# A change to a kernel

A Trainium2 kernel in raw Bass. Each change is traced through the code before it is run; then its result is given, and at the end why.

## The inputs

From the reference program:

~~~python
kernel_name = 'mk_flamingo_gated_d2_seqx_r4_f86d08'
~~~

The reference program's inputs, by name, type and shape:

~~~text
x: float32 [16, 100, 256]
ctx_768: float32 [16, 361, 192]
g_xattn: float32 [2]
g_ffn: float32 [2]
L0_xattn_Wq: float32 [256, 256]
L0_xattn_bq: float32 [256]
L0_xattn_Wk: float32 [192, 256]
L0_xattn_bk: float32 [256]
L0_xattn_Wv: float32 [192, 256]
L0_xattn_bv: float32 [256]
L0_xattn_W1: float32 [256, 512]
L0_xattn_b1: float32 [512]
L0_xattn_W2: float32 [512, 256]
L0_xattn_b2: float32 [256]
L0_ffn_Wq: float32 [256, 512]
L0_ffn_bq: float32 [512]
L0_ffn_bn_gamma: float32 [64]
L0_ffn_bn_beta: float32 [64]
L0_ffn_sub_key0: float32 [32, 32]
L0_ffn_sub_key1: float32 [32, 32]
L0_ffn_expert_down: float32 [256, 256]
L0_ffn_expert_up: float32 [256, 256]
L1_xattn_Wq: float32 [256, 512]
L1_xattn_Wk: float32 [192, 512]
L1_xattn_Wv: float32 [192, 512]
L1_xattn_Wo: float32 [512, 256]
L1_xattn_bo: float32 [256]
L1_ffn_w1: float32 [8, 256, 1024]
L1_ffn_w2: float32 [8, 1024, 256]
~~~

## The kernel

This version passes the check below. Parts that the changes do not touch are left out, as marked.

~~~python
from contextlib import ExitStack
import concourse.bass as bass
from concourse import mybir
F32 = mybir.dt.float32
BF16 = mybir.dt.bfloat16
F32R = mybir.dt.float32r
ALU = mybir.AluOpType
ACT = mybir.ActivationFunctionType
AX = mybir.AxisListType
B, S, D = 16, 100, 256
M, DC = 361, 192
DT = DC - 128
# ... lines 13 to 19 left out
TOP, NKEY, NEXP = 4, 32, 256
# ... lines 21 to 23 left out
def program(nc, x, ctxT, g_xattn, g_ffn, Wq0, bq0, Wk0, bk0, Wv0, bv0, W1, b1, W2, b2, Wqf, bqf, gamma, beta,
            key0, key1, downT, up, Wq1, Wk1, Wv1, Wo1, bo1, w1T, w2, out):
    with ExitStack() as stack:
# ... lines 27 to 31 left out
        def bank(n, *dims, parts=128, dt=F32):
            size = 1
            for d in dims:
                size *= d
            ap = psum[0:parts, n, 0:size] if dt == F32 else psum[0:parts, n, :].bitcast(dt)[:, 0:size]
            if len(dims) == 1:
                return ap
            names = " ".join("abc"[:len(dims)])
            return ap.rearrange(f"p ({names}) -> p {names}", **{n: d for n, d in zip("abc", dims)})
# ... lines 41 to 60 left out
        hidden = sb("hidden", [S, B, NEXP])
        qall = sb("qall", [128, 4, B * S])
        qstat = sb("qstat", [128, 4, B, 6])
        prod = sb("prod", [128, 2, D])
# ... lines 65 to 75 left out
        downs = sb1("downs", [128, 2, NEXP])
# ... lines 77 to 81 left out
        v0 = sb1("v0", [128, 3, H0, 32])
# ... lines 83 to 88 left out
        ring_free = [sem(f"ring_free{i}") for i in range(4)]
# ... lines 90 to 92 left out
        tail_full = sem("tail_full"); tail_free = sem("tail_free")
# ... lines 94 to 98 left out
        ctx_hi = sem("ctx_hi"); ctx_lo = sem("ctx_lo"); ctx_mix = sem("ctx_mix")
        biased = sem("biased"); parts_hi = sem("parts_hi"); parts_ready = sem("parts_ready")
        rden_ready = sem("rden_ready"); qstat_done = sem("qstat_done"); mul_done = sem("mul_done")
        def need(eng, s, value):
# ... lines 103 to 112 stand in the diff
            order = RING if not isinstance(b, int) or b < B - 1 else [n for n in RING if n not in NEXT]
            i = order.index(name)
            return i % 4, b * (len(RING) // 4) + i // 4 + 1
        def stb(name, b):
# ... lines 117 to 123 stand in the diff
                step(i * 2 + 1, 1, True, True, True)
                step(i * 2 + 2, 0, True, True, True)
            step(B - 1, 1, True, True, False)
            step(B, 0, False, True, False)
# ... lines 128 to 136 left out
        def split_mix(dve, n, hi, mix):
            dve.wait_ge(hi, 2 * n + 2)
            nc.vector.scalar_tensor_tensor(cparts[:, 2, :], cparts[:, 3, :].bitcast(F32), negupper[:], ctx[:, 1, :], ALU.mult,
                                           ALU.add).then_inc(mix, 1)
# ... lines 141 to 145 left out
        with nc.Block() as block:
            @block.sync
            def _(sp):
# ... lines 149 to 170 left out
                sp.dma_start(downs[:], downT.rearrange("(k p) n -> p k n", p=128)).then_inc(loaded, 16)
# ... lines 172 to 177 left out
                def load_stacks(b, p):
                    bk, n = ring("k1", b - 1)
                    sp.wait_ge(ring_free[bk], n + 1)
# ... lines 181 to 209 left out
            def _(pool):
# ... lines 211 to 238 left out
                for i in range(2):
                    nc.gpsimd.tensor_tensor(quads[:, i, :], quads[:, i, :], quads[:, i + 2, :], ALU.add).then_inc(halves, 1)
                pool.wait_ge(halves, 2)
                nc.gpsimd.tensor_tensor(pairmask[:], quads[:, 0, :], quads[:, 1, :], ALU.add).then_inc(halves, 1)
# ... lines 243 to 248 left out
                nc.gpsimd.tensor_scalar(gb2[:], b2b[:], tgate[0:S, 0:1], None, ALU.mult).then_inc(consts_ready, 1)
                nc.gpsimd.tensor_scalar(gbo[:], bo1b[:], tgate[0:S, 1:2], None, ALU.mult).then_inc(consts_ready, 1)
                nc.gpsimd.tensor_scalar(bv0m[:], bv0b[:], lastmask[:], None, ALU.mult).then_inc(consts_ready, 1)
                pool.wait_ge(consts_ready, 6)
                def root1(b):
                    pool.wait_ge(ln1_var, b + 1)
                    nc.gpsimd.tensor_tensor(vare[:, 0, :], mv[:, 0, 1:2], eps[:], ALU.add).then_inc(ln1_eps, 1)
                    pool.wait_ge(ln1_eps, b + 1)
                    nc.gpsimd.tensor_tensor(rstd[:, 0, :], vare[:, 0, :], half[0:S, :], ALU.pow).then_inc(ln1_rstd, 1)
                def bias_residual(b):
                    pool.wait_ge(xl1_ready, b + 1)
                    nc.gpsimd.tensor_tensor(xs[:, b, :], xs[:, b, :], gb2[:], ALU.add).then_inc(biased, 1)
                def mask_queries(b):
                    bk, n = ring("q", b - 1)
                    pool.wait_ge(ring_free[bk], n + 1)
                    nc.gpsimd.tensor_tensor(
                        qm[:], qT[:].unsqueeze(2).broadcast_to([128, 2, 2, S]),
                        pairmask[:].unsqueeze(1).unsqueeze(3).broadcast_to([128, 2, 2, S]), ALU.mult).then_inc(q_masked, 1)
                    pool.wait_ge(q_hi, b + 1)
                    nc.gpsimd.tensor_tensor(qlo[:], qm[:], qhi[:].bitcast(F32), ALU.subtract).then_inc(q_lo, 1)
                def step(b, p, attn, after, more):
# ... lines 270 to 272 left out
                    if after:
                        t = b - 1
                        pool.wait_ge(ln2_var, t + 1)
                        nc.gpsimd.tensor_tensor(vare[:, 1, :], mv[:, 1, 1:2], eps[:], ALU.add).then_inc(ln2_eps, 1)
# ... lines 277 to 287 left out
            def _(act):
# ... lines 289 to 294 left out
                def drain_tail(name, b, dst, src, func=ACT.Copy):
                    act.wait_ge(tail_full, tail(name, b) + 1)
                    nc.scalar.activation(dst, src, func).then_inc(tail_free, 1)
# ... lines 298 to 301 left out
                def drain_xT(b):
                    bk, n = ring("xT", b - 1)
                    act.wait_ge(ring_full[bk], n + 1)
                    nc.scalar.activation(xT[:], bank(bk, 2, S), ACT.Copy).then_inc(ring_free[bk], 1)
                def round_queries(b):
                    act.wait_ge(q_masked, b + 1)
                    nc.scalar.activation(qhi[:], qm[:], ACT.Identity).then_inc(q_hi, 1)
                def step(b, p, attn, after, more):
                    t = b - 1
                    if after:
                        drain_tail("oT", t, oT[:, 0:2, :], bank(7, 2, S))
                    if more:
                        bk, n = ring("v2", b)
                        act.wait_ge(ring_full[bk], n + 1)
                        split_hi(act, b + 1, ctx_loaded, ctx_hi)
# ... lines 317 to 338 stand in the diff
                for c in range(2):
                    round_keys(0, c)
                drain_xT(0)
                round_queries(0)
                steps(act, step)
            @block.vector
            def _(dve):
# ... lines 346 to 362 left out
                def norm_apply(b, k, rstd_sem, ready):
                    dve.wait_ge(rstd_sem, b + 1)
                    nc.vector.tensor_scalar(xl[:, k, :], xs[:, b, :], mv[:, k, 0:1], rstd[:, k, :], ALU.subtract,
                                            ALU.mult).then_inc(ready, 1)
                def key_remainder(b, c):
                    bk, n = ring(f"k{c}", b - 1)
                    dve.wait_ge(k_hi, 2 * b + c + 1)
                    nc.vector.scalar_tensor_tensor(klo[:, c, :], bank(bk, MP), bk0s[:, c:c + 1], khi[:, c, :].bitcast(F32),
                                                   ALU.add, ALU.subtract).then_inc(ring_free[bk], 1)
                def bias_queries(b):
                    bk, n = ring("q", b - 1)
                    dve.wait_ge(ring_full[bk], n + 1)
                    nc.vector.tensor_tensor(qT[:], bank(bk, 2, S), bq0s[:].unsqueeze(2).broadcast_to([128, 2, S]),
                                            ALU.add).then_inc(ring_free[bk], 1)
                def step(b, p, attn, after, more):
                    t = b - 1
                    def drain_values(mc):
                        bk, n = ring(f"v{mc}", b)
                        dve.wait_ge(ring_full[bk], n + 1)
                        src = bank(bk, H0, D0)
                        if mc < 2:
                            nc.vector.tensor_tensor(v0[:, mc, :, 0:D0], src, bv0b[:].rearrange("p (h d) -> p h d", h=H0),
                                                    ALU.add).then_inc(ring_free[bk], 1)
                        else:
                            nc.vector.scalar_tensor_tensor(v0[:, mc, :, 0:D0], src, lastmask[:],
                                                           bv0m[:].rearrange("p (h d) -> p h d", h=H0), ALU.mult,
                                                           ALU.add).then_inc(ring_free[bk], 1)
                    def maxima(i):
                        bk, n = ring(f"s{i}", b)
# ... lines 392 to 399 stand in the diff
                        nc.vector.tensor_tensor(parts[:, c, 32:40], mx[:, 8 * c:8 * c + 8], parts[:, c, 0:8],
                                                ALU.subtract).then_inc(parts_ready, 1)
                    def spread(c):
                        dve.wait_ge(tail_full, tail(f"m{c}", t) + 1)
                        nc.vector.tensor_tensor(mxb[:, c, :, :],
                                                bank(7, S, parts=96, dt=BF16).unsqueeze(1).broadcast_to([96, 8, S]),
                                                partmask[:].unsqueeze(2).broadcast_to([96, 8, S]), ALU.mult).then_inc(tail_free, 1)
                    if attn:
                        drain_values(0)
                    if after:
                        dve.wait_ge(tail_full, tail("nat", t) + 1)
                        nat = bank(7, H0, 32, parts=S)
                        nc.vector.reciprocal(rden[:], nat[:, :, D0]).then_inc(rden_ready, 1)
                        dve.wait_ge(rden_ready, t + 1)
                        nc.vector.tensor_tensor(o[:, 0:D].rearrange("p (h d) -> p h d", h=H0), nat[:, :, 0:D0],
                                                rden[:].unsqueeze(2).broadcast_to([S, H0, D0]), ALU.mult).then_inc(tail_free, 1)
# ... lines 416 to 420 left out
                    if after:
                        dve.wait_ge(tail_full, tail("h", t) + 1)
                        nc.vector.tensor_tensor(h[:], bank(7, HID, parts=S), b1b[:], ALU.add).then_inc(tail_free, 1)
# ... lines 424 to 426 left out
                    if attn:
                        bk, n = ring("prod", b)
                        dve.wait_ge(ring_full[bk], n + 1)
                        if isinstance(b, int) and b == 0:
                            nc.vector.tensor_copy(prod[:], bank(bk, 2, D)).then_inc(ring_free[bk], 1)
                        else:
                            nc.vector.tensor_tensor(prod[:], bank(bk, 2, D), prod[:], ALU.add).then_inc(ring_free[bk], 1)
                    if attn:
                        for i in range(4):
                            maxima(i)
                    if after:
                        dve.wait_ge(tail_full, tail("y", t) + 1)
                        dve.wait_ge(biased, t + 1)
                        nc.vector.scalar_tensor_tensor(xs[:, t, :], bank(7, D, parts=S), tgate[0:S, 0:1], xs[:, t, :],
                                                       ALU.mult, ALU.add).then_inc(tail_free, 1)
                        dve.wait_ge(tail_free, tail("y", t) + 1)
                        norm(t, 1, ln2_stat, ln2_var, ln2_rstd, xl2_ready)
                    if attn:
                        maxima(4)
                        maxima(5)
                    if after:
# ... lines 448 to 458 stand in the diff
                        maxima(8)
                        maxima(9)
                    if after:
                        dve.wait_ge(tail_full, tail("qf", t) + 1)
# ... lines 463 to 474 stand in the diff
                    if after:
                        dve.wait_ge(tail_free, tail("qf", t) + 1)
                        carry()
                        for c in range(4):
                            nc.vector.bn_stats(qstat[:, c, t, :], qall[:, c, bass.ts(t, S)]).then_inc(qstat_done, 1)
                split_mix(dve, 0, ctx_hi, ctx_mix)
                norm(0, 0, ln1_stat, ln1_var, ln1_rstd, xl1_ready)
                norm_apply(0, 0, ln1_rstd, xl1_ready)
                for c in range(2):
                    key_remainder(0, c)
                bias_queries(0)
                steps(dve, step)
            @block.tensor
            def _(pe):
# ... lines 489 to 504 left out
                def transpose_x(b):
                    bk, n = ring("xT", b - 1)
                    need(pe, ring_free[bk], n)
                    pe.wait_ge(xl1_ready, b + 1)
                    for k in range(2):
                        last = nc.tensor.transpose(bank(bk, 2, S)[:, k, :], xl[:, 0, 128 * k:128 * k + 128], ident[0:S, 0:S])
                    last.then_inc(ring_full[bk], 1)
                def queries(b):
                    xbk, xn = ring("xT", b - 1)
                    bk, n = ring("q", b - 1)
                    need(pe, ring_free[bk], n)
                    pe.wait_ge(ring_free[xbk], xn + 1)
                    for mo in range(2):
                        for k in range(2):
                            last = nc.tensor.matmul(bank(bk, 2, S)[:, mo, :], wq0[:, k, 128 * mo:128 * mo + 128], xT[:, k, :],
                                                    start=k == 0, stop=k == 1)
                    last.then_inc(ring_full[bk], 1)
                def step(b, p, attn, after, more):
                    t = b - 1
                    def open_tail(name):
                        need(pe, tail_free, tail(name, t))
                    def scores(*heads):
                        for i in heads:
                            bk, n = ring(f"s{i}", b)
                            need(pe, ring_free[bk], n)
                            c, hd = divmod(i, 8)
                            nc.tensor.matmul(bank(bk, MP, parts=S), qstack[:, p, c, hd // 2, hd % 2, :], kstack[:, p, c, hd // 2, :],
                                             start=True, stop=True).then_inc(ring_full[bk], 1)
                    def put_parts(c):
                        open_tail(f"m{c}")
                        pe.wait_ge(parts_ready, 2 * b + c + 1)
                        nc.tensor.transpose(bank(7, S, parts=96, dt=BF16), parts[:, c, :], identb[0:S, 0:S]).then_inc(tail_full, 1)
                    def tscores(i):
                        g, mc = divmod(i, 3)
                        c = g // 2
                        hs = slice(4 * (g % 2), 4 * (g % 2) + 4)
                        if mc == 0 and g % 2 == 0:
                            pe.wait_ge(tail_free, tail(f"m{c}", t) + 1)
                        k, n = stb(f"t{i}", b)
                        need(pe, st_free[k], n)
                        dst = bank(4 + k, 4 * S)
                        nc.tensor.matmul(dst, negones[:], mxb[:, c, hs, :].rearrange("p h s -> p (h s)"), start=True, stop=False)
                        for a in range(2):
                            q = 2 * (g % 2) + a
                            last = nc.tensor.matmul(dst[:, 2 * S * a:2 * S * a + 2 * S], kstack[:, p, c, q, chunk[mc]],
                                                    qstack[:, p, c, q, :, :].rearrange("p a s -> p (a s)"), start=False, stop=a == 1)
                        last.then_inc(st_full[k], 1)
                    def values(i):
                        g, mc = divmod(i, 3)
                        if i == 0:
                            need(pe, o_free, b)
                        k, n = stb(f"t{i}", b)
                        pe.wait_ge(st_free[k], n + 1)
                        for j in range(4):
                            last = nc.tensor.matmul(psum[32 * j:32 * j + 32, 6, g * S:(g + 1) * S], v0[:, mc, 4 * g + j, :],
                                                    prob[:, g % 2, mc, j, :], start=mc == 0, stop=mc == 2)
                        if i == 11:
                            last.then_inc(o_full, 1)
# ... lines 563 to 566 left out
                    if after:
# ... lines 568 to 571 left out
                        last.then_inc(tail_full, 1)
# ... lines 573 to 575 left out
                    if after:
# ... lines 577 to 579 left out
                        last.then_inc(tail_full, 1)
# ... lines 581 to 592 left out
                    if after:
# ... lines 594 to 596 left out
                        last.then_inc(tail_full, 1)
                    if attn:
                        expert_product(1)
                    if after:
                        open_tail("hT")
                        for k in range(4):
                            last = nc.tensor.transpose(bank(7, 4, S)[:, k, :], h[:, 128 * k:128 * k + 128], ident[0:S, 0:S])
                        last.then_inc(tail_full, 1)
                    if attn:
                        pe.wait_ge(kstack_loaded, 12 * 16 * (b + 1))
                        pe.wait_ge(qstack_loaded, 12 * 16 * (b + 1))
                        scores(0, 1, 2, 3)
                    if after:
                        open_tail("y")
                        for k in range(4):
# ... lines 612 to 618 stand in the diff
                        pe.wait_ge(xl2_ready, t + 1)
                        open_tail("x2T")
                        for k in range(2):
                            last = nc.tensor.transpose(bank(7, 2, S)[:, k, :], xl[:, 1, 128 * k:128 * k + 128], ident[0:S, 0:S])
                        last.then_inc(tail_full, 1)
# ... lines 624 to 629 stand in the diff
                        for mo in range(4):
                            for k in range(2):
                                last = nc.tensor.matmul(bank(7, 4, S)[:, mo, :], wqf[:, k, 128 * mo:128 * mo + 128], xT2[:, k, :],
# ... lines 633 to 662 stand in the diff
                    keys(0, c)
                transpose_x(0)
                queries(0)
                steps(pe, step)
# ... lines 667 to 670 left out
        keyd = sb("keyd", [128, 128]); keyT = sb("keyT", [128, 128])
# ... lines 672 to 676 left out
        with nc.Block() as block:
# ... lines 678 to 683 left out
            def _(act):
                nc.scalar.activation(hidden[:], hidden[:], ACT.Gelu).then_inc(gelu_done, 1)
# ... lines 686 to 695 left out
            def _(pool):
# ... lines 697 to 699 left out
                nc.gpsimd.tensor_scalar(varq[:], varq[:], EPS, None, ALU.add).then_inc(rstdq_eps, 1)
# ... lines 701 to 703 left out
            def _(dve):
# ... lines 705 to 724 left out
                for i in range(4):
                    q = slice(32 * i, 32 * i + 32)
                    nc.vector.tensor_scalar(keyd[q, q], keys[q, :], keyr[q, :], None, ALU.mult).then_inc(keyd_ready, 1)
# ... lines 728 to 736 left out
        qn = sb("qn", [128, 4, S]); qsq = sb("qsq", [128, 4, S]); n2s = sb("n2s", [S, 16]); rn = sb("rn", [S, 16])
# ... lines 738 to 740 left out
        prb = sb("prb", [S, 8, 2, NKEY]); outer = sb("outer", [S, 8, NEXP]); wt = sb("wt", [S, NEXP]); beyond = sb("beyond", [S, 1])
        gw = sb("gw", [S, NEXP]); gT = sb("gT", [128, 2, S])
        ctx3_loaded = sem("ctx3_loaded"); ctx3_hi = sem("ctx3_hi"); ctx3_lo = sem("ctx3_lo"); ctx3_mix = sem("ctx3_mix")
# ... lines 744 to 747 left out
        f_full = sem("f_full"); f_free = sem("f_free"); r_full = sem("r_full"); r_free = sem("r_free")
        ln3_stat = sem("ln3_stat"); ln3_var = sem("ln3_var"); ln3_eps = sem("ln3_eps"); ln3_rstd = sem("ln3_rstd"); xl3_ready = sem("xl3_ready")
        ln4_stat = sem("ln4_stat"); ln4_var = sem("ln4_var"); ln4_eps = sem("ln4_eps"); ln4_rstd = sem("ln4_rstd"); xl4_ready = sem("xl4_ready")
        biased3 = sem("biased3"); rden1_ready = sem("rden1_ready")
        qn_ready = sem("qn_ready"); qsq_ready = sem("qsq_ready"); rn_ready = sem("rn_ready"); expo_ready = sem("expo_ready")
        top_ready = sem("top_ready"); floor_set = sem("floor_set"); marked_ready = sem("marked_ready"); kept_ready = sem("kept_ready")
        den_ready = sem("den_ready"); rdn_ready = sem("rdn_ready"); prb_ready = sem("prb_ready"); outer_ready = sem("outer_ready")
# ... lines 755 to 761 stand in the diff
            if not isinstance(b, int):
                return 7 + 5 * b + F3.index(name)
            uses = [(s, n) for s in range(-2, B) for n in F3 if (s < B - 2 if n in ("n2", "sc") else -1 <= s < B - 1)]
            return uses.index((b, name))
        def r3(name, t):
            return t * len(R3) + R3.index(name)
        def steps(eng, step):
# ... lines 769 to 771 left out
            with eng.Fori(1, B - 2) as b:
                step(b, True, True, True, True)
            step(B - 2, True, True, True, False)
            step(B - 1, True, True, False, False)
            step(B, False, True, False, False)
        with nc.Block() as block:
            @block.sync
            def _(sp):
# ... lines 780 to 783 left out
                def next_context(b):
                    sp.wait_ge(ctx3_lo, b)
                    sp.wait_ge(ctx3_mix, b)
# ... lines 787 to 793 left out
                sp.wait_ge(stored, 16 * B)
            @block.gpsimd
            def _(pool):
                nc.gpsimd.memset(score[:], FILL).then_inc(filled, 1)
                def root(b, k, var, eps_added, ready):
                    pool.wait_ge(var, b + 1)
                    nc.gpsimd.tensor_tensor(vare[:, k, :], mv[:, k, 1:2], eps[:], ALU.add).then_inc(eps_added, 1)
                    pool.wait_ge(eps_added, b + 1)
                    nc.gpsimd.tensor_tensor(rstd[:, k, :], vare[:, k, :], half[0:S, :], ALU.pow).then_inc(ready, 1)
                def step(b, attn, after, mix, choose):
                    t, m, f = b - 1, b + 1, b + 2
                    if choose:
                        pool.wait_ge(qn_ready, f + 1)
                        nc.gpsimd.tensor_tensor(qsq[:], qn[:], qn[:], ALU.mult).then_inc(qsq_ready, 1)
# ... lines 808 to 822 stand in the diff
                    if mix:
                        split_lo(pool, b + 1, ctx3_hi, ctx3_lo)
                        root(m, 0, ln3_var, ln3_eps, ln3_rstd)
                steps(pool, step)
            @block.scalar
            def _(act):
# ... lines 829 to 832 left out
                def step(b, attn, after, mix, choose):
                    t, m, f = b - 1, b + 1, b + 2
                    if choose:
                        nc.scalar.activation(qn[:], qall[:, :, bass.ts(f, S)], ACT.Identity, scale=qscale[:],
# ... lines 837 to 840 left out
                    if after:
                        act.wait_ge(r_full, r3("oT", t) + 1)
                        nc.scalar.activation(oT[:], bank(7, 4, S), ACT.Copy).then_inc(r_free, 1)
                    if attn:
                        for c in range(2, 4):
                            drain(f"k{c}", b, kT1[:, c, :], lambda k: bank(k, M))
                        for mc in range(2):
                            drain(f"v{mc}", b, v1[:, mc, :, :], lambda k: bank(k, H1, D1), ACT.Identity)
                        drain("v2", b, v1[:, 2, :, :], lambda k: bank(k, H1, D1), ACT.Identity, scale=lastmask[:])
                    if mix:
                        split_hi(act, b + 1, ctx3_loaded, ctx3_hi)
                    def exponentials(*heads):
                        for h in heads:
                            if attn:
                                k, n = a3(f"s{h}", b)
                                act.wait_ge(negmax_ready, H1 * b + h + 1)
                                nc.scalar.activation(p1[:, h, :], bank(k, M, parts=S), ACT.Exp, bias=negmax[:, h:h + 1],
                                                     accum_out=den1[:, h:h + 1]).then_inc(a_free[k], 1)
                    def drain_transposed(*heads):
                        for h in heads:
# ... lines 861 to 875 stand in the diff
                    if mix:
                        act.wait_ge(f_full, f3("x3T", b) + 1)
                        nc.scalar.activation(xT[:], bank(6, 2, S), ACT.Copy).then_inc(f_free, 1)
                    drain_transposed(6, 7)
                    if choose:
                        act.wait_ge(f_free, f3("sc", b) + 1)
# ... lines 882 to 884 left out
            def _(dve):
# ... lines 886 to 894 left out
                def norm_apply(b, k, rstd_sem, ready):
                    dve.wait_ge(rstd_sem, b + 1)
                    nc.vector.tensor_scalar(xl[:, k, :], xs[:, b, :], mv[:, k, 0:1], rstd[:, k, :], ALU.subtract,
                                            ALU.mult).then_inc(ready, 1)
                def step(b, attn, after, mix, choose):
                    t, m, f = b - 1, b + 1, b + 2
                    if after:
# ... lines 902 to 904 left out
                        nc.vector.tensor_tensor(o[:].rearrange("p (h d) -> p h d", h=H1), bank(5, H1, D1, parts=S),
                                                rden1[:].unsqueeze(2).broadcast_to([S, H1, D1]), ALU.mult).then_inc(pv_free, 1)
                    if mix:
                        dve.wait_ge(marked_ready, 16 * m + 16)
                        dve.wait_ge(expo_ready, m + 1)
                        nc.vector.scalar_tensor_tensor(kept[:], marked[:, :, 0:NKEY], TAKEN / 2, expo[:], ALU.is_ge,
                                                       ALU.mult).then_inc(kept_ready, 1)
# ... lines 912 to 916 left out
                        nc.vector.tensor_tensor(prb[:].rearrange("p h s k -> p (h s) k"), kept[:], rdn[:].unsqueeze(2).broadcast_to([S, 16, NKEY]),
                                                ALU.mult).then_inc(prb_ready, 1)
                        dve.wait_ge(prb_ready, m + 1)
                    if attn:
                        k, n = a3("q", b)
                        dve.wait_ge(a_full[k], n + 1)
                        nc.vector.tensor_tensor(qz1[:], bank(k, 4, S).unsqueeze(2).broadcast_to([128, 4, 2, S]),
                                                headmask1[:].unsqueeze(1).unsqueeze(3).broadcast_to([128, 4, 2, S]),
                                                ALU.mult).then_inc(a_free[k], 1)
                    if mix:
                        nc.vector.tensor_tensor(outer[:].rearrange("p h (i j) -> p h i j", i=8),
                                                prb[:, :, 0, 0:8].unsqueeze(3).broadcast_to([S, 8, 8, NKEY]),
                                                prb[:, :, 1, :].unsqueeze(2).broadcast_to([S, 8, 8, NKEY]), ALU.mult).then_inc(outer_ready, 1)
                        nc.vector.reduce_sum(beyond[:], prb[:, :, 0, 8:NKEY], AX.XY).then_inc(beyond_ready, 1)
                    if after:
                        dve.wait_ge(r_full, r3("y", t) + 1)
                        dve.wait_ge(biased3, t + 1)
                        nc.vector.scalar_tensor_tensor(xs[:, t, :], bank(7, D, parts=S), tgate[0:S, 1:2], xs[:, t, :], ALU.mult,
# ... lines 935 to 951 stand in the diff
                                k, n = a3(f"s{i}", b)
# ... lines 953 to 983 stand in the diff
                        for g in range(16):
                            nc.vector.max(top8[:, g, :], score[:, g, :]).then_inc(top_ready, 1)
                        dve.wait_ge(top_ready, 16 * f + 16)
# ... lines 987 to 993 left out
            def _(pe):
                def step(b, attn, after, mix, choose):
# ... lines 996 to 1006 left out
                    def transposed(h):
                        if attn:
                            need(pe, t_free, H1 * b + h)
                            k, n = a3(f"s{h}", b)
                            pe.wait_ge(a_free[k], n + 1)
                            for mc in range(3):
                                last = nc.tensor.transpose(bank(4, 3, S)[:, mc, :], p1[:, h, chunk[mc]], ident[0:S, 0:S])
                            last.then_inc(t_full, 1)
                    def attend(h):
                        if attn:
                            if h == 0:
                                need(pe, pv_free, b)
                            pe.wait_ge(t_free, H1 * b + h + 1)
                            for mc in range(3):
                                last = nc.tensor.matmul(bank(5, H1, D1, parts=S)[:, h, :], pT1[:, h, mc, :], v1[:, mc, h, :],
                                                        start=mc == 0, stop=mc == 2)
                            if h == H1 - 1:
                                last.then_inc(pv_full, 1)
                    def scores(h):
                        if attn:
                            k, n = a3(f"s{h}", b)
                            need(pe, a_free[k], n)
                            nc.tensor.matmul(bank(k, M, parts=S), qz1[:, h // 2, h % 2, :], kT1[:, h // 2, :], start=True,
                                             stop=True).then_inc(a_full[k], 1)
                    if attn:
                        pe.wait_ge(ctx3_lo, b + 1)
                        pe.wait_ge(ctx3_mix, b + 1)
# ... lines 1034 to 1041 left out
                    if attn:
                        k, n = a3("q", b)
                        need(pe, a_free[k], n)
                        pe.wait_ge(f_free, f3("x3T", b - 1) + 1)
# ... lines 1046 to 1052 left out
                    if after:
                        need(pe, r_free, r3("y", t))
                        for k in range(4):
                            last = nc.tensor.matmul(bank(7, D, parts=S), oT[:, k, :], wo1[:, k, :], start=k == 0, stop=k == 3)
                        last.then_inc(r_full, 1)
                    if choose:
                        need(pe, f_free, f3("n2", b))
                        pe.wait_ge(qsq_ready, f + 1)
                        for c in range(4):
                            last = nc.tensor.matmul(bank(6, 4, 4, parts=S)[:, c, :], qsq[:, c, :], ones4[:], start=True, stop=True)
                        last.then_inc(f_full, 1)
                    if attn:
                        values_of(0)
                        values_of(1)
# ... lines 1067 to 1106 stand in the diff
                    attend(2)
                    scores(6)
                    transposed(4)
                    attend(3)
                    scores(7)
                    transposed(5)
                    attend(4)
                    if mix:
                        pe.wait_ge(xl3_ready, m + 1)
# ... lines 1116 to 1121 stand in the diff
                    transposed(7)
                    attend(6)
                    attend(7)
                steps(pe, step)
# ... lines 1126 to 1151 left out
~~~

## The check

Each version is built for the chip and then run in the instruction-level simulator with its race detector on. The run must end, and the outputs must be finite and agree with the reference within bounds. A version can fail by a data race, a semaphore race, a deadlock, NaN or inf, wrong values, a read of memory that it has not written, or a refusal by the build. The simulator fills memory that was never written with NaN and refuses most reads of bytes that still belong to an earlier tile.

## Change 1, to the kernel above

~~~diff
--- before.py
+++ after.py
@@ -103,10 +103,10 @@
             if not isinstance(value, int) or value > 0:
                 eng.wait_ge(s, value)
         NEXT = ["k0", "k1", "xT", "q"]
-        RING = ["v0", "v1", "v2", "prod", "s0", "s1", "s2", "s3", "s4", "s5", "s6", "s7", "k0", "k1", "s8", "s9", "s10", "s11",
-                "xT", "s12", "q", "s13", "s14", "s15"]
+        RING = ["v0", "v1", "v2", "prod", "s0", "s1", "s2", "s3", "s4", "s5", "xT", "s6", "q", "s7", "k0", "k1", "s8", "s9", "s10",
+                "s11", "s12", "s13", "s14", "s15"]
         ST = [f"t{i}" for i in range(12)]
-        TAIL = ["nat", "oT", "h", "hT", "y", "x2T", "qf", "down", "m0", "m1"]
+        TAIL = ["nat", "oT", "h", "hT", "y", "x2T", "m0", "qf", "down", "m1"]
         def ring(name, b):
             if isinstance(b, int) and b < 0:
                 return NEXT.index(name), 0
@@ -117,7 +117,10 @@
             i = ST.index(name)
             return i % 2, b * (len(ST) // 2) + i // 2
         def tail(name, t):
-            return t * len(TAIL) + TAIL.index(name) + 2
+            if isinstance(t, int) and t < 0:
+                return ["m0", "m1"].index(name)
+            order = TAIL if not isinstance(t, int) or t < B - 1 else [n for n in TAIL if n not in ("m0", "m1")]
+            return t * len(TAIL) + order.index(name) + 2
         def steps(eng, step):
             step(0, 0, True, False, True)
             with eng.Fori(0, (B - 2) // 2) as i:
@@ -317,22 +320,25 @@
                     if after:
                         drain_tail("hT", t, hT[:], bank(7, 4, S), ACT.Relu)
                     if more:
+                        drain_xT(b + 1)
                         round_keys(b + 1, 0)
                     if after:
                         drain_tail("x2T", t, xT2[:], bank(7, 2, S))
                     if more:
                         round_keys(b + 1, 1)
-                        drain_xT(b + 1)
-                    if after:
-                        drain_tail("down", t, hidden[:, t, :], bank(7, NEXP, parts=S))
-                    if attn:
-                        for i in range(12):
+                        round_queries(b + 1)
+                    def exponentials(*chunks):
+                        for i in chunks:
                             sb_, n = stb(f"t{i}", b)
                             act.wait_ge(st_full[sb_], n + 1)
                             nc.scalar.activation(prob[:, i // 3 % 2, i % 3, :, :], bank(4 + sb_, 4, S), ACT.Exp,
                                                  scale=D0 ** -0.5).then_inc(st_free[sb_], 1)
-                            if more and i == 2:
-                                round_queries(b + 1)
+                    if attn:
+                        exponentials(0, 1)
+                    if after:
+                        drain_tail("down", t, hidden[:, t, :], bank(7, NEXP, parts=S))
+                    if attn:
+                        exponentials(*range(2, 12))
                         act.wait_ge(o_full, b + 1)
                         nc.scalar.activation(oTp[:], bank(6, 4, S), ACT.Copy).then_inc(o_free, 1)
                 split_hi(act, 0, ctx_loaded, ctx_hi)
@@ -392,8 +398,8 @@
                         dve.wait_ge(ring_full[bk], n + 1)
                         nc.vector.reduce_max(mx[:, i:i + 1], bank(bk, M, parts=S), AX.X).then_inc(ring_free[bk], 1)
                     def split(c):
-                        for i in range(4):
-                            bk, n = ring(f"s{8 * c + 4 + i}", b)
+                        last_uses = dict(ring(f"s{8 * c + i}", b) for i in range(4, 8))
+                        for bk, n in last_uses.items():
                             dve.wait_ge(ring_free[bk], n + 1)
                         nc.vector.tensor_copy(parts[:, c, 0:8], mx[:, 8 * c:8 * c + 8]).then_inc(parts_hi, 1)
                         dve.wait_ge(parts_hi, 2 * b + c + 1)
@@ -448,11 +454,15 @@
                         norm_apply(t, 1, ln2_rstd, xl2_ready)
                     if attn:
                         maxima(6)
+                    if more:
+                        bias_queries(b + 1)
+                    if attn:
                         maxima(7)
+                        split(0)
                     if more:
                         key_remainder(b + 1, 0)
                     if attn:
-                        split(0)
+                        spread(0)
                     if more:
                         key_remainder(b + 1, 1)
                     if attn:
@@ -463,12 +473,7 @@
                         nc.vector.tensor_tensor(qall[:, :, bass.ts(t, S)], bank(7, 4, S), bqfs[:].unsqueeze(2).broadcast_to([128, 4, S]),
                                                 ALU.add).then_inc(tail_free, 1)
                     if attn:
-                        for i in range(10, 13):
-                            maxima(i)
-                        if more:
-                            bias_queries(b + 1)
-                        spread(0)
-                        for i in range(13, 16):
+                        for i in range(10, 16):
                             maxima(i)
                         split(1)
                         spread(1)
@@ -612,7 +617,15 @@
                             last = nc.tensor.matmul(bank(7, D, parts=S), hT[:, k, :], w2s[:, k, :], start=k == 0, stop=k == 3)
                         last.then_inc(tail_full, 1)
                     if attn:
-                        scores(4, 5, 6, 7)
+                        scores(4, 5)
+                    if more:
+                        transpose_x(b + 1)
+                    if attn:
+                        scores(6)
+                    if more:
+                        queries(b + 1)
+                    if attn:
+                        scores(7)
                     if more:
                         keys(b + 1, 0)
                     if after:
@@ -624,6 +637,7 @@
                     if more:
                         keys(b + 1, 1)
                     if attn:
+                        put_parts(0)
                         scores(8, 9)
                     if after:
                         open_tail("qf")
@@ -633,30 +647,18 @@
                                                         start=k == 0, stop=k == 1)
                         last.then_inc(tail_full, 1)
                     if attn:
-                        scores(10, 11)
-                    if more:
-                        transpose_x(b + 1)
-                    if after:
-                        open_tail("down")
-                        for k in range(2):
-                            last = nc.tensor.matmul(bank(7, NEXP, parts=S), xT2[:, k, :], downs[:, k, :], start=k == 0, stop=k == 1)
-                        last.then_inc(tail_full, 1)
-                    if attn:
-                        scores(12)
-                    if more:
-                        queries(b + 1)
-                    if attn:
-                        put_parts(0)
-                        scores(13, 14, 15)
+                        scores(10, 11, 12, 13, 14, 15)
                         for mc in range(3):
                             bk, n = ring(f"v{mc}", b)
                             pe.wait_ge(ring_free[bk], n + 1)
-                        for i in range(12):
+                        tscores(0)
+                        tscores(1)
+                    if attn:
+                        for i in range(2, 12):
                             if i == 4:
                                 put_parts(1)
                             tscores(i)
-                            if i >= 2:
-                                values(i - 2)
+                            values(i - 2)
                         values(10)
                         values(11)
                 for c in range(2):
@@ -755,7 +757,7 @@
         halved = sem("halved"); wt_ready = sem("wt_ready"); beyond_ready = sem("beyond_ready"); wt_whole = sem("wt_whole"); gw_ready = sem("gw_ready")
         A3 = {n: i for i, n in enumerate(["k0", "k1", "q", "k2", "k3", "v0", "v1", "v2"] + [f"s{i}" for i in range(H1)])}
         R3 = ["oT", "y", "x4T", "out"]
-        F3 = ["n2", "gT", "y2", "sc", "x3T"]
+        F3 = ["n2", "gT", "y2", "x3T", "sc"]
         def a3(name, b):
             return A3[name] % 4, b * (len(A3) // 4) + A3[name] // 4
         def f3(name, b):
@@ -808,15 +810,13 @@
                     if attn:
                         pool.wait_ge(xl3_ready, b + 1)
                         nc.gpsimd.tensor_tensor(xs[:, b, :], xs[:, b, :], gbo[:], ALU.add).then_inc(biased3, 1)
-                    if mix:
-                        pool.wait_ge(outer_ready, m + 1)
-                        nc.gpsimd.tensor_tensor(outer[:, 0:4, :], outer[:, 0:4, :], outer[:, 4:8, :], ALU.add).then_inc(halved, 1)
+                    if after:
+                        root(t, 1, ln4_var, ln4_eps, ln4_rstd)
+                    if mix:
                         pool.wait_ge(halved, 2 * m + 1)
                         nc.gpsimd.tensor_tensor(outer[:, 0:2, :], outer[:, 0:2, :], outer[:, 2:4, :], ALU.add).then_inc(halved, 1)
                         pool.wait_ge(halved, 2 * m + 2)
                         nc.gpsimd.tensor_tensor(wt[:], outer[:, 0, :], outer[:, 1, :], ALU.add).then_inc(wt_ready, 1)
-                    if after:
-                        root(t, 1, ln4_var, ln4_eps, ln4_rstd)
                     if choose:
                         pool.wait_ge(f_free, f3("n2", b) + 1)
                         nc.gpsimd.tensor_tensor(rn[:], n2s[:], half[0:S, :].broadcast_to([S, 16]), ALU.pow).then_inc(rn_ready, 1)
@@ -861,15 +861,16 @@
                             if attn:
                                 act.wait_ge(t_full, H1 * b + h + 1)
                                 nc.scalar.activation(pT1[:, h, :, :], bank(4, 3, S), ACT.Copy).then_inc(t_free, 1)
-                    exponentials(0, 1)
+                    exponentials(0, 1, 2)
                     if after:
                         act.wait_ge(r_full, r3("x4T", t) + 1)
                         nc.scalar.activation(xT2[:], bank(7, 2, S), ACT.Copy).then_inc(r_free, 1)
+                    drain_transposed(0)
                     if mix:
                         act.wait_ge(f_full, f3("gT", b) + 1)
                         nc.scalar.activation(gT[:], bank(6, 2, S), ACT.Copy).then_inc(f_free, 1)
-                    exponentials(2)
-                    for h in range(5):
+                    exponentials(3)
+                    for h in range(1, 5):
                         drain_transposed(h)
                         exponentials(h + 3)
                     drain_transposed(5)
@@ -935,17 +936,14 @@
                                                        ALU.add).then_inc(r_free, 1)
                         dve.wait_ge(r_free, r3("y", t) + 1)
                         norm(t, 1, ln4_stat, ln4_var)
+                    if mix:
+                        dve.wait_ge(outer_ready, m + 1)
+                        nc.vector.tensor_tensor(outer[:, 0:4, :], outer[:, 0:4, :], outer[:, 4:8, :], ALU.add).then_inc(halved, 1)
                     if choose:
                         dve.wait_ge(f_full, f3("n2", b) + 1)
                         nc.vector.tensor_scalar(n2s[:], bank(6, 16, parts=S), TINY, None, ALU.max).then_inc(f_free, 1)
                     if after:
                         norm_apply(t, 1, ln4_rstd, xl4_ready)
-                    if mix:
-                        dve.wait_ge(beyond_ready, m + 1)
-                        dve.wait_ge(wt_ready, m + 1)
-                        nc.vector.tensor_tensor(wt[:, NEXP - 1:NEXP], wt[:, NEXP - 1:NEXP], beyond[:], ALU.add).then_inc(wt_whole, 1)
-                        dve.wait_ge(wt_whole, m + 1)
-                        nc.vector.tensor_tensor(gw[:], wt[:], hidden[:, m, :], ALU.mult).then_inc(gw_ready, 1)
                     def maxima(*heads):
                         for i in heads:
                             if attn:
@@ -953,31 +951,37 @@
                                 dve.wait_ge(a_full[k], n + 1)
                                 nc.vector.tensor_reduce(negmax[:, i:i + 1], bank(k, M, parts=S), AX.X, ALU.max,
                                                         negate=True).then_inc(negmax_ready, 1)
-                    maxima(0, 1, 2)
+                    maxima(0, 1)
+                    if mix:
+                        dve.wait_ge(beyond_ready, m + 1)
+                        dve.wait_ge(wt_ready, m + 1)
+                        nc.vector.tensor_tensor(wt[:, NEXP - 1:NEXP], wt[:, NEXP - 1:NEXP], beyond[:], ALU.add).then_inc(wt_whole, 1)
+                        dve.wait_ge(wt_whole, m + 1)
+                        nc.vector.tensor_tensor(gw[:], wt[:], hidden[:, m, :], ALU.mult).then_inc(gw_ready, 1)
+                    maxima(2, 3)
                     if after:
                         dve.wait_ge(r_full, r3("out", t) + 1)
                         nc.vector.scalar_tensor_tensor(xs[:, t, :], bank(7, D, parts=S), tgate[0:S, 3:4], xs[:, t, :], ALU.mult,
                                                        ALU.add).then_inc(r_free, 1)
-                    maxima(3)
+                    maxima(4)
                     if mix:
                         dve.wait_ge(f_full, f3("y2", b) + 1)
                         nc.vector.scalar_tensor_tensor(xs[:, m, :], bank(6, D, parts=S), tgate[0:S, 2:3], xs[:, m, :], ALU.mult,
                                                        ALU.add).then_inc(f_free, 1)
                         dve.wait_ge(f_free, f3("y2", b) + 1)
                         norm(m, 0, ln3_stat, ln3_var)
-                    maxima(4)
+                    maxima(5)
+                    if mix:
+                        norm_apply(m, 0, ln3_rstd, xl3_ready)
+                    maxima(6)
+                    if mix:
+                        split_mix(dve, b + 1, ctx3_hi, ctx3_mix)
+                    maxima(7)
                     if choose:
                         dve.wait_ge(f_full, f3("sc", b) + 1)
                         dve.wait_ge(rn_ready, f + 1)
                         nc.vector.tensor_tensor(score[:, :, 0:NKEY], bank(6, 16, NKEY, parts=S), rn[:].unsqueeze(2).broadcast_to([S, 16, NKEY]),
                                                 ALU.mult).then_inc(f_free, 1)
-                    maxima(5)
-                    if mix:
-                        norm_apply(m, 0, ln3_rstd, xl3_ready)
-                    maxima(6)
-                    if mix:
-                        split_mix(dve, b + 1, ctx3_hi, ctx3_mix)
-                    maxima(7)
                     if choose:
                         dve.wait_ge(f_free, f3("sc", b) + 1)
                         carry()
@@ -1067,40 +1071,35 @@
                         values_of(2)
                     scores(0)
                     scores(1)
+                    scores(2)
                     if after:
                         need(pe, r_free, r3("x4T", t))
                         pe.wait_ge(xl4_ready, t + 1)
                         for k in range(2):
                             last = nc.tensor.transpose(bank(7, 2, S)[:, k, :], xl[:, 1, 128 * k:128 * k + 128], ident[0:S, 0:S])
                         last.then_inc(r_full, 1)
+                    transposed(0)
                     if mix:
                         need(pe, f_free, f3("gT", b))
                         pe.wait_ge(gw_ready, m + 1)
                         for k in range(2):
                             last = nc.tensor.transpose(bank(6, 2, S)[:, k, :], gw[:, 128 * k:128 * k + 128], ident[0:S, 0:S])
                         last.then_inc(f_full, 1)
-                    scores(2)
-                    transposed(0)
+                    scores(3)
+                    transposed(1)
+                    attend(0)
                     if after:
                         need(pe, r_free, r3("out", t))
                         for k in range(2):
                             last = nc.tensor.matmul(bank(7, D, parts=S), xT2[:, k, :], prod[:, k, :], start=k == 0, stop=k == 1)
                         last.then_inc(r_full, 1)
-                    scores(3)
-                    transposed(1)
-                    attend(0)
+                    scores(4)
+                    transposed(2)
+                    attend(1)
                     if mix:
                         need(pe, f_free, f3("y2", b))
                         for k in range(2):
                             last = nc.tensor.matmul(bank(6, D, parts=S), gT[:, k, :], ups[:, k, :], start=k == 0, stop=k == 1)
-                        last.then_inc(f_full, 1)
-                    scores(4)
-                    transposed(2)
-                    attend(1)
-                    if choose:
-                        need(pe, f_free, f3("sc", b))
-                        for c in range(4):
-                            last = nc.tensor.matmul(bank(6, 4, 128, parts=S)[:, c, :], qn[:, c, :], keyT[:], start=True, stop=True)
                         last.then_inc(f_full, 1)
                     scores(5)
                     transposed(3)
@@ -1116,6 +1115,11 @@
                         need(pe, f_free, f3("x3T", b))
                         for k in range(2):
                             last = nc.tensor.transpose(bank(6, 2, S)[:, k, :], xl[:, 0, 128 * k:128 * k + 128], ident[0:S, 0:S])
+                        last.then_inc(f_full, 1)
+                    if choose:
+                        need(pe, f_free, f3("sc", b))
+                        for c in range(4):
+                            last = nc.tensor.matmul(bank(6, 4, 128, parts=S)[:, c, :], qn[:, c, :], keyT[:], start=True, stop=True)
                         last.then_inc(f_full, 1)
                     transposed(6)
                     attend(5)
~~~

### Trace

1. Hunks, in order.
 - RING moves xT and q among s5–s7; k0, k1 stay after s7. TAIL becomes nat, oT, h, hT, y, x2T, m0, qf, down, m1.
 - `tail` gets a branch for t < 0 and a shorter order for t = B-1.
 - Scalar: `drain_xT` and `round_queries` move earlier. `down` is drained between exponentials (0,1) and (2..11).
 - `split` waits through a dict of ring banks.
 - Vector: `bias_queries`, `split(0)`, `spread(0)` and maxima 10–15 move.
 - Tensor: `transpose_x`, `queries` and `put_parts(0)` move. The block containing `open_tail("down")` and the `downs` matmuls is deleted. tscores(0), (1) are split off.
 - Third block: F3 swaps x3T and sc. The first halving of `outer` moves from GpSimd to Vector, root(t,1) moves up, and gw, maxima, norm, score and drains are reordered. Tensor order there changes for gT, out, y2 and sc.

2. Ring order against tensor issue order. The new indices are v0..v2 = 0..2, prod 3, s0..s5 = 4..9, xT 10, s6 11, q 12, s7 13, k0 14, k1 15, s8..s15 = 16..23. Tensor issues scores(0..3), scores(4, 5), `transpose_x`, scores(6), `queries`, scores(7), keys 0, keys 1, scores(8, 9), scores(10..15). This matches. For b = 0, xT is bank 2, n = 2, and its previous owner is s2 (index 6, n = 1), freed by maxima(2). The q slot is bank 0, n = 3, with previous owner s4 (index 8), freed by maxima(4). Both are freed earlier in vector order, so there is no cycle. At b = B-1 the four names drop out and the 20 remaining uses stay in order.

3. Does the dict in `split` lose a needed wait? For c = 0, b = 0: s4 gives (0,2), s5 (1,2), s6 (3,2), s7 (1,3). The dict keeps bank 0 → 2, bank 1 → 3, bank 3 → 2. The wait `ring_free[1] >= 4` covers s5 as well, since s7's reuse of bank 1 needs s5 freed. For c = 1, s12..s15 are indices 20..23, four distinct banks. The `mx` columns 4 to 7 are covered. Columns 0 to 3 sit in earlier uses of the same ring banks: s0 bank 0, s1 bank 1, s2 bank 2, s3 bank 3. Bank 2's s2 is not waited for by name, but `transpose_x` needed it freed, then `queries` waited on the xT drain and `bias_queries` waited on q's full semaphore before `split(0)`. That closes it.

4. Query path in step 0. Scalar `drain_xT(1)` waits for ring_full of bank 2, which `transpose_x(1)` supplies. `queries` waits for that drain. `bias_queries(1)` comes after maxima(6). GpSimd `mask_queries` waits for q's ring_free, and scalar `round_queries(1)` waits for q_masked. k0 and k1 are needed by scalar before `round_queries`. Tensor issues them after `queries` and scores(7), and scores(7) needs bank 1's s5 freed. k0 (bank 2, n = 3) needs xT freed, and k1 (bank 3, n = 3) needs s6 freed by maxima(6). None waits on `round_queries`, so no cycle is found. The GpSimd position of `mask_queries` is in omitted lines.

5. Tail counts in step 0, t = -1. `tail("m0", -1)` = 0 and `tail("m1", -1)` = 1. `put_parts(0)` opens with no wait and raises tail_full to 1. `spread(0)` waits for 1 and raises tail_free to 1. At i = 4, `put_parts(1)` needs tail_free ≥ 1 and raises tail_full to 2. `spread(1)` raises tail_free to 2. Vector reaches `spread(0)` after `split(0)` and key_remainder(1,0), whose k0 was issued before `put_parts(0)`. Step 0 closes with both counts at 2.

6. Tail counts in step 1, t = 0. The positions are nat 2, oT 3, h 4, hT 5, y 6, x2T 7, m0 8, qf 9, down 10, m1 11. The tensor producers give tail_full: nat 3, oT 4, h 5, hT 6, y 7, x2T 8, m0 9, qf 10. The drains follow one by one: scalar drains oT, hT and x2T. Vector drains nat, h and y, then m0 by `spread(0)`, then qf. So tail_free also reaches 10.

7. Who produces `down`? The old code had `open_tail("down")`, two matmuls with `downs[:, k, :]`, then `last.then_inc(tail_full, 1)`. The diff removes all of these lines. After `scores(10, 11, 12, 13, 14, 15)` and the v-bank waits the new code runs `tscores(0)`, `tscores(1)`, then a second `if attn:` directly. No added line contains "down" on the tensor engine. Could an omitted tensor line supply it? Omitted lines are unchanged by the diff, and the old producer was the deleted one. An additional one in the passing code would have broken its own count of ten tails per step. The producer is gone.

8. Consequence in step 1. Scalar runs exponentials(0, 1), then `drain_tail("down", 0, ...)`, which waits for `tail_full >= 11`. Tensor has brought it to 10. Tensor proceeds: tscores(0) and (1), then i = 2 uses slot 0, whose wait is met by exponential 0, and values(0). Then i = 3 uses slot 1, met by exponential 1, and values(1). At i = 4 it calls `put_parts(1)`, whose `open_tail("m1")` needs `tail_free >= 11`. The count is 10, and the eleventh increment is the one attached to scalar's down drain. The eleventh tail_full increment is the one attached to tensor's m1 transpose, behind that wait.

9. Can anything else break the pair? `tail_free` is raised by scalar drains and by vector drains. Vector has finished qf, and its next tail use is `spread(1)`, waiting for tail_full ≥ `tail("m1", 0) + 1` = 12. It cannot move. Scalar's stream is strict FIFO by the Trainium skill's TensorE page (ACT/DVE queues), so later exponentials cannot pass the drain. Tensor, scalar and vector all stop in the first trip of the Fori, i = 0.

10. A race before that point? `spread(0)` at step 1 writes mxb[:, 0], read by step 0's tscores. The m0 transpose is issued behind those matmuls, and the skill's TensorE page states that MATMULs complete in program order, so its tail_full increment comes after them. `parts` column block 0 is rewritten by `split(0)` of step 1. Step 0's `spread(0)` waited on the transpose that read it. Bank 7 changes hands only through `open_tail` and tail_free. Nothing visible precedes the stop.

11. Third block, briefly. F3 order n2, gT, y2, x3T, sc agrees with tensor's new order. In the new `f3`, the head uses are n2 and sc at s = -2, then five at s = -1, giving 7 for s = 0, which matches `7 + 5 * b`. Vector's first halving waits on `outer_ready`, and GpSimd waits `halved >= 2m + 1`. Tensor's x4T follows scores(2), while scalar runs exponentials(0, 1, 2) first, which vector feeds with maxima(0, 1) and maxima(2, 3). Vector's gw comes before maxima(2) and needs only GpSimd's wt. Execution never gets here.

12. Weighing. The certain fault is the missing `down` producer. It is met on every schedule in step 1, where scalar waits for tail_full 11 and tensor for tail_free 11. Wrong `hidden` values would have followed, but the run stops before any output is stored. A hang is forecast.

Verdict before the run: it deadlocks (chance of passing: 2 in 100).

### Result

The version deadlocked.

~~~text
DeadlockException: Deadlock detected!
simulate(): machine quiescent with 9 timeline(s) still parked — deadlock:
  Core 0: PE waits for ACT, ACT waits for PE.
  The program has branches, so an instruction said to be still to come may never run.
  Core 0: PE is stuck at I-1788 (RegisterAlu, just before kernel.py:541): tail_free (Sem124) is 10 and must be >= 11. ACT I-525 (Activation, kernel.py:300) adds 1 on each pass of its loop, and ACT is stuck in that loop at I-4323; 37 more instructions would add to it.
  Core 0: ACT is stuck at I-4323 (FusedRegOps, just before kernel.py:300): tail_full (Sem123) is 10 and must be >= 11. PE I-1600 (Matmult, kernel.py:576) adds 1 on each pass of its loop, and PE is stuck in that loop at I-1788; 33 more instructions would add to it.
  Core 0: PL is stuck at I-417 (TensorTensor, kernel.py:258): ln1_var (Sem126) is 3 and must be >= 4. DVE I-870 (BNStatsAggregate, kernel.py:368) adds 1 on each pass of its loop, and DVE is stuck in that loop at I-990; 1 more instruction would add to it.
  Core 0: DVE is stuck at I-990 (TensorTensor, kernel.py:410): tail_full (Sem123) is 10 and must be >= 12. PE I-1600 (Matmult, kernel.py:576) adds 1 on each pass of its loop, and PE is stuck in that loop at I-1788; 33 more instructions would add to it.
  Core 0: SP is 
~~~

## Trying a fix

Steps 7 and 8 found this fault: PE waits for tail_free (Sem124) 11 and ACT for tail_full (Sem123) 11, both counts at 10, because the "down" producer is gone. A repair must restore it between tscores(1) and tscores(2), matching TAIL and ACT's drain order.

~~~diff
--- before.py
+++ after.py
@@ -654,4 +654,9 @@
                         tscores(0)
                         tscores(1)
+                    if after:
+                        open_tail("down")
+                        for k in range(2):
+                            last = nc.tensor.matmul(bank(7, NEXP, parts=S), xT2[:, k, :], downs[:, k, :], start=k == 0, stop=k == 1)
+                        last.then_inc(tail_full, 1)
                     if attn:
                         for i in range(2, 12):
~~~

In the first trip the restored matmuls wait for qf's drain, raise tail_full to 11 and release ACT, whose drain raises tail_free to 11 for m1. In step(B) the shorter order still puts "down" after qf. The remaining risk is a fault hidden behind the hang, above all in the reordered third block, whose printed counts for F3, R3 and halved agree; left-out lines keep some doubt. Chance of passing: 87 in 100.

The patched version passed the check.

The run confirms that the missing producer was the fault; the patched version was not run on a chip. The patch cures it by restoring deleted work, adds no needless order and keeps the change. "must restore it between tscores(1) and tscores(2)" is too strong: any place after the qf block and before `put_parts(1)` keeps `TAIL`'s order, for example before `tscores(0)`. No hunk is proven alone.

## Why change 1 failed

Where each increment adds 1, as on tail_full and tail_free, a `wait_ge` needs as many increments as its target counts, so every name in `TAIL` needs one producer and one drain in each step that counts it. The rule comes from `tail` and the code's waits. Before the change, tensor's `down` block ahead of `scores(12)` kept the count whole. A chip would hang too (not run), because the cycle is in the semaphore waits themselves.

The trace in hindsight. Steps 7, 8 and 9 decided it and hold.

Steps 2, 3 and 4 are false in their ring counts, because `ring` ends in `+ 1`. Step 2: "bank 2, n = 2" is n = 3, "index 6, n = 1" is n = 2, "bank 0, n = 3" is n = 4. Step 3: "(0,2), s5 (1,2), s6 (3,2), s7 (1,3)" is (0,3), (1,3), (3,3), (1,4), "bank 0 → 2, bank 1 → 3, bank 3 → 2" is 0 → 3, 1 → 4, 3 → 3, and "`ring_free[1] >= 4`" is >= 5. Step 4: k0 and k1 "n = 3" are n = 4. Step 11: "needs only GpSimd's wt" is false; the code also waits for `beyond_ready`.

Step 4's `mask_queries` position and step 12's "before any output is stored" rest on left-out lines. The failing run left step 11's third block untested; the patched version passed with it.

To carry over. When blocks are reordered around a shared semaphore whose targets come from a name list, check that every listed name still has one producer and one drain in each step that counts it, and count the first step in which all of them run.
